# FFN tile stores moved to the ScalarE queue, and the final combine split into two pipelined halves

A Trainium2 kernel in raw Bass, reviewed for correctness before it was run.

## The reference

~~~python
import numpy as np
import jax
import jax.numpy as jnp
def _softmax(x, axis=-1):
    return jax.nn.softmax(x, axis=axis)
def _gelu(x):
    return jax.nn.gelu(x, approximate=True)
def _silu(x):
    return jax.nn.silu(x)
def _sigmoid(x):
    return jax.nn.sigmoid(x)
def _layernorm(x, axis=-1, eps=1e-05):
    m = jnp.mean(x, axis=axis, keepdims=True)
    v = jnp.var(x, axis=axis, keepdims=True)
    return (x - m) / jnp.sqrt(v + eps)
def _scatter_add(tgt, idx, src, axis=0):
    return tgt.at[idx].add(src)
def _segment_sum(src, seg, n):
    return jax.ops.segment_sum(src, seg, n)
kernel_name = 'mk_adj_ffn_d1_adj_r2_0b26ac'
def setup_inputs(seed: int=0):
    np.random.seed(seed)
    _w = jnp.asarray
    def _rec_inputs():
        import jax
        import jax.numpy as jnp
        _gk = jax.random.key(seed)
        x = -0.0002928 + 1 * jax.random.normal(jax.random.fold_in(_gk, 1), (8, 1024, 128), jnp.float32)
        _w = (1.0 + jnp.arange(1024, dtype=jnp.float32)) ** (-0.5)
        _w = _w / _w.mean()
        _pij = jnp.clip(0.0078125 * _w[:, None] * _w[None, :], 0.0, 1.0)
        _a = jax.random.uniform(jax.random.fold_in(_gk, 2), (8, 1024, 1024)) < _pij
        adj = _a.astype(jnp.int32)
        return (x, adj)
    x, adj = _rec_inputs()
    def _L0_gnn_setup():
        import jax, jax.numpy as jnp
        import numpy as np
        B, N, DIN, DOUT = (16, 512, 128, 128)
        NEG_SLOPE = 0.2
        key = jax.random.key(seed)
        k1, k2, k3, k4 = jax.random.split(key, 4)
        h = jax.random.normal(k1, (B, N, DIN), dtype=jnp.float32)
        adj_mask = jax.random.randint(k2, (B, N, N), 0, 2, dtype=jnp.int32)
        W = jax.random.normal(k3, (DOUT, DIN), dtype=jnp.float32) * (1.0 / np.sqrt(DIN))
        a = jax.random.normal(k4, (2 * DOUT,), dtype=jnp.float32) * (1.0 / np.sqrt(2 * DOUT))
        return {'h': h, 'adj_mask': adj_mask, 'W': W, 'a': a}
    _L0_gnn_all = _L0_gnn_setup()
    _L0_gnn_in = {k: v for k, v in _L0_gnn_all.items() if k in ('W', 'a')}
    del _L0_gnn_all
    def _L0_ffn_setup():
        import jax, jax.numpy as jnp
        import numpy as np
        B, S, D, F, E, K = (8, 1024, 128, 512, 8, 2)
        key = jax.random.key(seed)
        ks = jax.random.split(key, 10)
        s = 0.02
        return {'x': jax.random.normal(ks[0], (B, S, D), dtype=jnp.float32), 'Wr': jax.random.normal(ks[1], (D, E), dtype=jnp.float32) * s, 'W1s': jax.random.normal(ks[2], (D, F), dtype=jnp.float32) * s, 'b1s': jnp.zeros((F,), dtype=jnp.float32), 'W2s': jax.random.normal(ks[3], (F, D), dtype=jnp.float32) * s, 'b2s': jnp.zeros((D,), dtype=jnp.float32), 'W1p': jax.random.normal(ks[4], (E, D, F), dtype=jnp.float32) * s, 'b1p': jnp.zeros((E, F), dtype=jnp.float32), 'W2p': jax.random.normal(ks[5], (E, F, D), dtype=jnp.float32) * s, 'b2p': jnp.zeros((E, D), dtype=jnp.float32)}
    _L0_ffn_all = _L0_ffn_setup()
    _L0_ffn_in = {k: v for k, v in _L0_ffn_all.items() if k in ('Wr', 'W1s', 'b1s', 'W2s', 'b2s', 'W1p', 'b1p', 'W2p', 'b2p')}
    del _L0_ffn_all
    return {'x': x, 'adj': adj, 'L0_gnn_W': _L0_gnn_in['W'], 'L0_gnn_a': _L0_gnn_in['a'], 'L0_ffn_Wr': _L0_ffn_in['Wr'], 'L0_ffn_W1s': _L0_ffn_in['W1s'], 'L0_ffn_b1s': _L0_ffn_in['b1s'], 'L0_ffn_W2s': _L0_ffn_in['W2s'], 'L0_ffn_b2s': _L0_ffn_in['b2s'], 'L0_ffn_W1p': _L0_ffn_in['W1p'], 'L0_ffn_b1p': _L0_ffn_in['b1p'], 'L0_ffn_W2p': _L0_ffn_in['W2p'], 'L0_ffn_b2p': _L0_ffn_in['b2p']}
def reference(x, adj, L0_gnn_W, L0_gnn_a, L0_ffn_Wr, L0_ffn_W1s, L0_ffn_b1s, L0_ffn_W2s, L0_ffn_b2s, L0_ffn_W1p, L0_ffn_b1p, L0_ffn_W2p, L0_ffn_b2p):
    import jax
    import jax.numpy as jnp
    def _L0_gnn_ref(h, adj_mask, W, a):
        import jax, jax.numpy as jnp
        import numpy as np
        B, N, DIN, DOUT = (16, 512, 128, 128)
        NEG_SLOPE = 0.2
        Wh = jnp.einsum('bnd,od->bno', h, W)
        d = Wh.shape[-1]
        a1, a2 = (a[:d], a[d:])
        ei = Wh @ a1
        ej = Wh @ a2
        e = ei[:, :, None] + ej[:, None, :]
        e = jnp.where(e > 0, e, NEG_SLOPE * e)
        e = jnp.where(adj_mask == 0, -jnp.inf, e)
        alpha = jax.nn.softmax(e, axis=-1)
        alpha = jnp.where(jnp.isnan(alpha), 0.0, alpha)
        h_out = jnp.einsum('bij,bjo->bio', alpha, Wh)
        return h_out
    def _L0_ffn_ref(x, Wr, W1s, b1s, W2s, b2s, W1p, b1p, W2p, b2p):
        import jax, jax.numpy as jnp
        import numpy as np
        B, S, D, F, E, K = (8, 1024, 128, 512, 8, 2)
        gelu = lambda t: jax.nn.gelu(t, approximate=False)
        shared = gelu(x @ W1s + b1s) @ W2s + b2s
        rw = jax.nn.softmax(x @ Wr, axis=-1)
        topw, topi = jax.lax.top_k(rw, K)
        topw = topw / jnp.sum(topw, axis=-1, keepdims=True)
        mask = jnp.sum(jax.nn.one_hot(topi, E, dtype=topw.dtype) * topw[..., None], axis=-2)
        h = gelu(jnp.einsum('bsd,edf->bsef', x, W1p) + b1p)
        priv = jnp.einsum('bsef,efd->bsed', h, W2p) + b2p
        routed = jnp.einsum('bsed,bse->bsd', priv, mask)
        return shared + routed
    x = x + _L0_gnn_ref(_layernorm(x, axis=-1), adj, L0_gnn_W, L0_gnn_a)
    x = x + _L0_ffn_ref(_layernorm(x, axis=-1), L0_ffn_Wr, L0_ffn_W1s, L0_ffn_b1s, L0_ffn_W2s, L0_ffn_b2s, L0_ffn_W1p, L0_ffn_b1p, L0_ffn_W2p, L0_ffn_b2p)
    return x
_drawn_inputs = setup_inputs
def setup_inputs(seed=0):
    import zlib
    import numpy as np
    out = dict(_drawn_inputs(seed))
    spreads = {'L0_ffn_b1s': (0.0, 0.376),
     'L0_ffn_b2s': (0.0, 0.1),
     'L0_ffn_b1p': (0.0, 0.513),
     'L0_ffn_b2p': (0.0, 0.1)}
    factors = {}
    for name, (base, spread) in spreads.items():
        noise = np.random.default_rng([zlib.crc32(name.encode()), seed]).standard_normal(out[name].shape)
        drawn = base * np.exp(spread * noise) if base else spread * noise
        out[name] = jnp.asarray(drawn.astype(out[name].dtype))
    for name, factor in factors.items():
        out[name] = (out[name] * factor).astype(out[name].dtype)
    return out
~~~

## The kernel before

This version passed the check below.

Parts that the change does not touch are left out, as marked.

~~~python
from contextlib import ExitStack
import concourse.bass as bass
from concourse import mybir
F32 = mybir.dt.float32
F32R = mybir.dt.float32r
BF16 = mybir.dt.bfloat16
I32 = mybir.dt.int32
U32 = mybir.dt.uint32
ALU = mybir.AluOpType
ACT = mybir.ActivationFunctionType
AX = mybir.AxisListType.X
RMAX = bass.bass_isa.ReduceOp.max
P = 128
SLOPE = 0.2
EPS = 1e-5
TINY = 1e-30
HUGE = 3.0e38
def gnn_moe_layer(nc, x, adj, gnn_W, gnn_a, Wr, W1s, b1s, W2s, b2s, W1p, b1p, W2p, b2p, out):
    NB, N, D = x.shape
    F = W1s.shape[1]
    E = Wr.shape[1]
    NT = N // P
    NC = F // P
    H = 512
    NH = N // H
    T = 512
    TB = T // P
    TSH = T.bit_length() - 1
    GROUPS = [NB - 2, 2]
    assert D == P and N % H == 0 and sum(GROUPS) == NB and 2 * D + 2 * D <= H
    GT = [(2 * g * N - E) // T + E for g in GROUPS]
    REG = [g * N + T for g in GROUPS]
    GBASE = [0, E * REG[0] + T]
    SHARED = GBASE[1] + E * REG[1] + T
    ROWS = SHARED + NB * N
    ST = NB * N // T
    TILE0 = [0, GT[0] + ST]
    NTILES = GT[0] + ST + GT[1]
    COMB = T // P
    ROUNDS = NB * NT // COMB
    ROUNDS_A = GROUPS[0] * NT // COMB
    PAIRS = NTILES // 2 - 2
    COMB_PAIR = PAIRS - ROUNDS_A
    B_PAIR = (TILE0[1] - 4) // 2
    PART0 = [0, GT[0], TILE0[1], NTILES]
    assert NTILES % 2 == 0 and 2 * COMB_PAIR > GT[0] + 2
    GM = max(GT)
    ctx = ExitStack()
    with ctx:
        def sb(name, shape, dt):
            return ctx.enter_context(nc.sbuf_tensor(name, shape, dt))
        def sem(name):
            return ctx.enter_context(nc.semaphore(name))
        def sems(name, n=2):
            return [sem(f"{name}{i}") for i in range(n)]
        bank = [ctx.enter_context(nc.psum_tensor(f"bank{i}", [P, H], F32)) for i in range(8)]
        wsplit = nc.dram_tensor("wsplit", [E + 1, P, 2, 2 * F], F32, kind="Internal").ap()
        xrows = nc.dram_tensor("xrows", [ROWS, D], F32, kind="Internal").ap()
        yrows = [nc.dram_tensor(f"yrows{i}", [n * T, D], F32, kind="Internal").ap()
                 for i, n in enumerate((GT[0], ST, GT[1]))]
        ident = sb("ident", [P, P], F32)
        identb = sb("identb", [P, P], BF16)
# ... lines 63 to 81 left out
        NBR = (E + 1) * (NC + 1)
# ... lines 83 to 102 left out
        R = sb("R", [P, 2, N], F32)
        PT = sb("PT", [P, 2, N], F32)
# ... lines 105 to 156 left out
        yTs = over_masks(T)
        ys = over_masks(2, TB, D)
        g12 = over_masks(COMB, 2, D)
        gsh, oa, ob, ot = (over_masks(COMB, D) for _ in range(4))
        hh = sb("hh", [P, 2, NC, T], F32R)
        hl = sb("hl", [P, 2, NC, T], F32R)
# ... lines 163 to 170 left out
        yTp, xTp, yRp = (bank[4], bank[7]), bank[5], bank[6]
        s_zero, s_iota, s_const = sem("s_zero"), sem("s_iota"), sem("s_const")
        s_par, s_wt, s_wcopy, s_wirep = sem("s_par"), sem("s_wt"), sem("s_wcopy"), sem("s_wirep")
        s_brow, s_bT, s_btab = sem("s_brow"), sem("s_bT"), sem("s_btab")
        s_wraw, s_whi, s_wlo, s_wst = sems("s_wraw"), sem("s_whi"), sem("s_wlo"), sems("s_wst")
        s_x, s_adj, s_msk = sems("s_x"), sems("s_adj"), sem("s_msk")
        s_stat, s_lnsum, s_lnsq, s_var = sems("s_stat"), sems("s_lnsum"), sems("s_lnsq"), sems("s_var")
        s_vareps, s_rstd = sems("s_vareps"), sems("s_rstd")
        s_xn, s_xnt, s_xnT, s_Whp, s_Whc, s_ei = (sem(n) for n in ("s_xn", "s_xnt", "s_xnT", "s_Whp", "s_Whc", "s_ei"))
        s_mx, s_M, s_cM, s_BD, s_nB, s_E1, s_crow = (sem(n) for n in ("s_mx", "s_M", "s_cM", "s_BD", "s_nB", "s_E1", "s_crow"))
        s_mT, s_R, s_PT, s_at = sem("s_mT"), sem("s_R"), sem("s_PT"), sem("s_at")
        s_den, s_rden, s_res = sem("s_den"), sem("s_rden"), sem("s_res")
        s_xn2, s_xn2t, s_x2T, s_lg, s_route, s_mm = (sem(n) for n in ("s_xn2", "s_xn2t", "s_x2T", "s_lg", "s_route", "s_mm"))
        s_yslot = sem("s_yslot")
        s_oh, s_hit, s_gslot = sem("s_oh"), sem("s_hit"), sem("s_gslot")
        s_dm, s_ed, s_gate, s_rank, s_pos, s_slot = (sem(n) for n in ("s_dm", "s_ed", "s_gate", "s_rank", "s_pos", "s_slot"))
        s_carry, s_scat, s_shx = sem("s_carry"), sems("s_scat"), sems("s_shx")
        s_tstep, s_tab, s_tabS, s_tail = sem("s_tstep"), sem("s_tab"), sem("s_tabS"), sem("s_tail")
        s_xin, s_w1, s_w2 = sems("s_xin"), sems("s_w1"), sems("s_w2")
        s_xT, s_xh, s_xl, s_hp, s_hf, s_hh, s_hl = (sem(n) for n in ("s_xT", "s_xh", "s_xl", "s_hp", "s_hf", "s_hh", "s_hl"))
        s_yT, s_yTs, s_yR, s_ys, s_yst = sem("s_yT"), sem("s_yTs"), sem("s_yR"), sem("s_ys"), sems("s_yst")
        s_g, s_gsh, s_oa, s_ob, s_ot, s_out = sems("s_g", COMB), sem("s_gsh"), sem("s_oa"), sem("s_ob"), sem("s_ot"), sem("s_out")
        s_alone = sem("s_alone")
        block = ctx.enter_context(nc.Block())
        def stage1(eng, ahead, attend):
            def at(b):
                return b, b % 2, b // 2
            ahead(at(0))
            attend(at(0), None, at(1))
            attend(at(1), at(0), at(2))
            attend(at(2), at(1), at(3))
            with eng.Fori(1, NB // 2 - 1) as p:
                attend((2 * p + 1, 1, p), (2 * p, 0, p), (2 * p + 2, 0, p + 1))
                attend((2 * p + 2, 0, p + 1), (2 * p + 1, 1, p), (2 * p + 3, 1, p + 1))
            attend(at(NB - 1), at(NB - 2), None)
            attend(None, at(NB - 1), None)
        def stage2(step, loop):
            for k in range(4):
                step(k, k % 2)
            loop()
            for k in range(NTILES - 2, NTILES + 2):
                step(k, k % 2)
        def alone(eng):
            eng.sem_inc(s_alone, 1)
        def isint(v):
            return isinstance(v, int)
        @block.sync
        def _(sp):
            sp.dma_start(Wg[:, :], gnn_W).then_inc(s_par, 16)
            with nc.allow_non_contiguous_dma(reason="256 values once"):
                sp.dma_start(acol[:, :], gnn_a.rearrange("(k o) -> o k", k=2)).then_inc(s_par, 16)
            sp.dma_start(Wr_sb[:, :], Wr).then_inc(s_par, 16)
            def load_x(b, q, half):
                if not (isint(half) and half == 0):
                    sp.wait_ge(s_x[q], 16 * half)
                    alone(sp)
                sp.dma_start(res[:, bass.ds(b * NT, NT), :], x[b].rearrange("(t p) d -> p t d", p=P)).then_inc(s_x[q], 16)
            load_x(0, 0, 0)
            load_x(1, 1, 0)
# ... lines 230 to 233 left out
            sp.dma_start(brow[n1 + E:NBR, :], b2s.rearrange("(a p) -> a p", a=1)).then_inc(s_brow, 16)
            with sp.Fori(1, NB // 2) as h:
                load_x(2 * h, 0, h)
                load_x(2 * h + 1, 1, h)
            def raw_weights(e):
                if e >= 2:
                    sp.wait_ge(s_wlo, e - 1)
                src1, src2 = (W1p[e], W2p[e]) if e < E else (W1s, W2s)
                sp.dma_start(wraw[:, e % 2, 0, :], src1).then_inc(s_wraw[e % 2], 16)
                sp.dma_start(wraw[:, e % 2, 1, :].rearrange("p (c d) -> p c d", c=NC),
# ... lines 244 to 251 left out
            for g in range(2):
                r = GBASE[g] + E * REG[g]
                sp.dma_start(xrows[r:r + T, :].rearrange("(k p) d -> p k d", p=P), zrow[:, :, :]).then_inc(s_tail, 16)
            def store_x2(b, q, half):
                sp.wait_ge(s_xn2, b + 1)
                alone(sp)
                if not (isint(half) and half == 0):
                    sp.wait_ge(s_shx[q], 16 * half)
                    alone(sp)
                sp.dma_start(xrows[bass.ds(SHARED + b * N, N), :].rearrange("(t p) d -> p t d", p=P),
# ... lines 262 to 267 left out
            def tails(g):
                sp.wait_ge(s_tab, g + 1)
                for e in range(E):
                    r = sp.value_load(tab_tail[0:1, g, e:e + 1], min_val=0, max_val=ROWS - T)
                    sp.dma_start(xrows[bass.ds(r, T), :].rearrange("(k p) d -> p k d", p=P),
                                 zrow[:, :, :]).then_inc(s_tail, 16)
            def filled(g):
                for q in range(2):
                    sp.wait_ge(s_scat[q], 16 * 2 * NT * sum(GROUPS[:g + 1]) // 2)
                sp.wait_ge(s_tail, 16 * (2 + E * (g + 1)))
            def load_rows(k, r):
                if not (isint(k) and k < 2):
                    sp.wait_ge(s_xT, k - 1)
                    alone(sp)
                row = sp.value_load(tab_x[0:1, bass.ds(k, 1)], min_val=0, max_val=ROWS - T)
                sp.dma_start(xs[:, r, :, :], xrows[bass.ds(row, T), :].rearrange("(k p) d -> p k d", p=P)).then_inc(s_xin[r], 16)
            def load_w1(k, r):
                e = sp.value_load(tab_e[0:1, bass.ds(k, 1)], min_val=0, max_val=E)
                if not (isint(k) and k < 2):
                    sp.wait_ge(s_hp, NC * (k - 1))
                    alone(sp)
                sp.dma_start(w1[:, r, :].bitcast(F32), wsplit[e, :, 0, :]).then_inc(s_w1[r], 16)
                if not (isint(k) and k < 2):
                    sp.wait_ge(s_hf, NC * (k - 1))
                    alone(sp)
                sp.dma_start(b1[:, r, :], b1t[:, e, :]).then_inc(s_w1[r], 16)
            def load_w2(k, r):
                e = sp.value_load(tab_e[0:1, bass.ds(k, 1)], min_val=0, max_val=E)
                if not (isint(k) and k < 2):
                    sp.wait_ge(s_yT, k - 1)
                    alone(sp)
                sp.dma_start(w2[:, r, :].bitcast(F32), wsplit[e, :, 1, :]).then_inc(s_w2[r], 16)
                if not (isint(k) and k < 2):
                    sp.wait_ge(s_yTs, k - 1)
                    alone(sp)
                sp.dma_start(b2[:, r, :], b2t[:, bass.ds(e, 1)]).then_inc(s_w2[r], 16)
            def store_y(k, r, half, part):
                sp.wait_ge(s_ys, k + 1)
                alone(sp)
                if not (isint(half) and half == 0):
                    sp.wait_ge(s_yst[r], 16 * half)
                    alone(sp)
                sp.dma_start(yrows[part][bass.ds((k - PART0[part]) * T, T), :].rearrange("(k p) d -> p k d", p=P),
                             ys[:, r, :, :]).then_inc(s_yst[r], 16)
            def part_of(k):
                return sum(k >= p for p in PART0[1:3])
            def step(k, r):
                h = k // 2 if isint(k) else None
                if isint(k):
                    if k + 1 < NTILES:
                        load_w1(k + 1, 1 - r)
                    if k < NTILES:
                        load_w2(k, r)
                    if k + 2 < NTILES:
                        load_rows(k + 2, r)
                    if k >= 2:
                        store_y(k - 2, r, h - 1, part_of(k - 2))
            def shared_rows(c, stored):
                if not (isint(c) and c == 0):
                    sp.wait_ge(s_oa, c)
                    alone(sp)
                for r in range(2):
                    sp.wait_ge(s_yst[r], 16 * stored)
                    alone(sp)
                sp.dma_start(gsh[:, :, :], yrows[1][bass.ds(c * T, T), :].rearrange("(k p) d -> p k d", p=P)).then_inc(s_gsh, 16)
            def store_out(c):
                sp.wait_ge(s_ot, c + 1)
                alone(sp)
                sp.dma_start(out.rearrange("b n d -> (b n) d")[bass.ds(c * T, T), :].rearrange("(k p) d -> p k d", p=P),
                             ot[:, :, :]).then_inc(s_out, 16)
            tails(0)
            filled(0)
            sp.wait_ge(s_mT, NB * NT)
            sp.wait_ge(s_wst[0], 16 * (E // 2 + 1))
            sp.wait_ge(s_wst[1], 16 * (E // 2))
            sp.wait_ge(s_btab, 1)
            sp.wait_ge(s_tabS, 2)
            load_rows(0, 0)
            load_rows(1, 1)
            load_w1(0, 0)
            step(0, 0)
            step(1, 1)
            store_x2(NB - 2, 0, NB // 2 - 1)
            store_x2(NB - 1, 1, NB // 2 - 1)
            tails(1)
            def pair(m, comb, first):
                if comb:
                    shared_rows(m - COMB_PAIR, m)
                load_w1(2 * m + 3, 1)
                load_w2(2 * m + 2, 0)
                load_rows(2 * m + 4, 0)
                store_y(2 * m, 0, m, part_of(2 * first))
                load_w1(2 * m + 4, 0)
                load_w2(2 * m + 3, 1)
                load_rows(2 * m + 5, 1)
                store_y(2 * m + 1, 1, m, part_of(2 * first + 1))
                if comb and first > COMB_PAIR:
                    store_out(m - COMB_PAIR - 1)
            for q in range(2):
                sp.wait_ge(s_shx[q], 16 * (NB // 2))
            assert COMB_PAIR < B_PAIR < PAIRS
            edges = {0, 1, COMB_PAIR, COMB_PAIR + 1, B_PAIR, PAIRS}
            for p in PART0[1:3]:
                edges |= {p // 2, (p + 1) // 2}
            edges = sorted(edges)
            for lo, hi in zip(edges, edges[1:]):
                if lo == B_PAIR:
                    filled(1)
                if hi - lo == 1:
                    pair(lo, lo >= COMB_PAIR, lo)
                else:
                    with sp.Fori(lo, hi) as m:
                        pair(m, lo >= COMB_PAIR, lo)
            store_out(ROUNDS_A - 1)
            for k in range(NTILES - 2, NTILES + 2):
                step(k, k % 2)
            for c in range(ROUNDS_A, ROUNDS):
                shared_rows(c, NTILES // 2)
                store_out(c)
            sp.wait_ge(s_out, 16 * ROUNDS)
        @block.gpsimd
        def _(pool):
            pool.memset(ident[:, :], 0.0)
            pool.memset(identb[:, :], 0.0)
            pool.memset(before[:, :], 0.0)
            pool.memset(onesb[:, :], 1.0)
            pool.memset(onesf[:, :], 1.0)
            pool.memset(zero_e[:, :], 0.0)
            pool.memset(minus_half[:, :], -0.5)
            pool.memset(coefM[:, 0:1], -1.0)
            pool.memset(coefM[:, 1:2], -SLOPE)
            pool.memset(coefM[:, 2:3], SLOPE - 1.0)
# ... lines 400 to 415 left out
            pool.tensor_copy(iota_t[:, :, :], iota_ti[:, :, :]).then_inc(s_const, 1)
            s0, s1 = GT[0], GT[0] + ST
            pool.iota(tab_x[:, s0:s1], [[T, ST]], base=SHARED, channel_multiplier=0).then_inc(s_tabS, 1)
            pool.iota(tab_e[:, s0:s1], [[0, ST]], base=E, channel_multiplier=0).then_inc(s_tabS, 1)
            def load_adj(b, q, half):
                if not (isint(b) and b < 2):
                    pool.wait_ge(s_mT, NT * (b - 1))
                    pool.wait_ge(s_adj[q], 32 * half)
                for k in range(2):
                    pool.dma_start(adjm[:, q, k * NT // 2:(k + 1) * NT // 2, :],
# ... lines 426 to 433 left out
            def batch_max(b):
                pool.wait_ge(s_mx, b + 1)
                if not (isint(b) and b == 0):
                    pool.wait_ge(s_cM, b)
                alone(pool)
                pool.partition_all_reduce(Mb[:, :], mx[:, :], P, RMAX).then_inc(s_M, 1)
            def scatter(b, q):
                pool.wait_ge(s_slot, b + 1)
                pool.wait_ge(s_xn2, b + 1)
                alone(pool)
                for c in range(2):
                    for t in range(NT):
                        pool.indirect_dma_start(xrows, bass.IndirectOffsetOnAxis(ap=sslot[:, q, c, t:t + 1], axis=0),
                                                xn2[:, q, t, :], None).then_inc(s_scat[q], 16)
            def ahead(nxt):
                b, q, half = nxt
                rstd(0, b)
                batch_max(b)
            def attend(cur, fin, nxt):
                if nxt:
                    load_adj(*nxt)
                if fin:
                    rstd(1, fin[0])
                if nxt:
                    rstd(0, nxt[0])
                if nxt:
                    batch_max(nxt[0])
                if fin:
                    scatter(fin[0], fin[1])
            load_adj(0, 0, 0)
            stage1(pool, ahead, attend)
            def gather(c, part):
                for i in range(COMB):
                    if not (isint(c) and c == 0):
                        pool.wait_ge(s_ot, c)
                        pool.wait_ge(s_g[i], 32 * c)
                    alone(pool)
                    for ch in range(2):
                        pool.indirect_dma_start(g12[:, i, ch, :], None, yrows[part],
                                                bass.IndirectOffsetOnAxis(ap=gslot[:, ch, i:i + 1], axis=0)).then_inc(s_g[i], 16)
            def load_slots(c):
                if not (isint(c) and c == 0):
                    for i in range(COMB):
                        pool.wait_ge(s_g[i], 32 * c)
                pool.tensor_copy(gslot[:, :, :], slots[:, :, bass.ds(c * COMB, COMB)]).then_inc(s_gslot, 1)
                pool.wait_ge(s_gslot, c + 1)
            pool.wait_ge(s_yslot, 2)
            for r in range(2):
                pool.wait_ge(s_yst[r], 16 * ((GT[0] + 1 - r) // 2))
            load_slots(0)
            gather(0, 0)
            with pool.Fori(1, ROUNDS_A) as c:
                load_slots(c)
                gather(c, 0)
            for r in range(2):
                pool.wait_ge(s_yst[r], 16 * (NTILES // 2))
            with pool.Fori(ROUNDS_A, ROUNDS) as c:
                load_slots(c)
                gather(c, 2)
        @block.tensor
        def _(pe):
            pe.wait_ge(s_const, 1)
            pe.wait_ge(s_par, 48)
            pe.transpose(tp[0][:, 0:P], Wg[:, :], ident[:, :])
            pe.matmul(ws[:, 0:2], Wg[:, :], acol[:, :], start=True, stop=True).then_inc(s_wt, 1)
            pe.wait_ge(s_brow, 64)
            pe.transpose(tp[1][:, 0:NBR], brow[:, :], ident[0:NBR, 0:NBR]).then_inc(s_bT, 1)
            pe.wait_ge(s_wirep, 1)
            pe.wait_ge(s_btab, 1)
            def project(b, q):
# ... lines 504 to 513 left out
                for g in range(3):
# ... lines 515 to 522 left out
                    if g < 2:
                        pe.matmul(tp[g][:, :], wirep[:, :], xnT[:, g * H:(g + 1) * H], start=True, stop=True).then_inc(s_ei, 1)
            def mask_T(b, q, jt):
                n = NT * b + jt
# ... lines 527 to 553 left out
            def logits(b):
                pe.wait_ge(s_x2T, 2 * b + 2)
                pe.wait_ge(s_Whc, 3 * NB if isint(b) and b == NB - 1 else 3 * (b + 2))
                if not (isint(b) and b == 0):
                    pe.wait_ge(s_carry, b + 2 if isint(b) and b > GROUPS[0] else b + 1)
                for t in range(NT):
                    i = pe.matmul(lgp[:, t, :], x2T[:, t * P:(t + 1) * P], Wr_sb[:, :], start=True, stop=True)
# ... lines 561 to 592 left out
            def rows_T(k, r):
                pe.wait_ge(s_xin[r], 16 * (k // 2 + 1) if isint(k) else 16 * half_of[0])
                if not (isint(k) and k == 0):
                    pe.wait_ge(s_xl, k)
# ... lines 597 to 599 left out
            def up(k, r, c):
                if c == 0:
                    pe.wait_ge(s_w1[r], 32 * (k // 2 + 1) if isint(k) else 32 * half_of[1])
                    pe.wait_ge(s_xl, k + 1)
                if not (isint(k) and k == 0):
                    pe.wait_ge(s_hf, NC * (k - 1) + c + 1)
                f = slice(c * P, (c + 1) * P)
                split_product(hps[c][:, :], w1[:, r, f], w1[:, r, F:][:, f], xh[:, r, :], xl[:, r, :], True, True).then_inc(s_hp, 1)
            def down(k, r, c):
                pe.wait_ge(s_hl, NC * k + c + 1)
                if c == 0:
                    pe.wait_ge(s_w2[r], 32 * (k // 2 + 1) if isint(k) else 32 * half_of[2])
                    if not (isint(k) and k < 2):
                        pe.wait_ge(s_yTs, k - 1)
# ... lines 614 to 617 left out
            def rows_back(k):
                pe.wait_ge(s_yTs, k + 1)
                if not (isint(k) and k == 0):
                    pe.wait_ge(s_ys, k)
                for t in range(TB):
                    i = pe.transpose(yRp[:, t * P:(t + 1) * P], yTs[:, t * P:(t + 1) * P], ident[:, :])
                i.then_inc(s_yR, 1)
            half_of = [None, None, None]
            def step(k, r):
                static = isint(k)
                for c in range(NC):
# ... lines 629 to 634 left out
                    if not static or 1 <= k <= NTILES:
                        down(k - 1, 1 - r, c)
            def loop():
                with pe.Fori(1, PAIRS) as m:
                    half_of[:] = [m + 2, m + 2, m + 1]
# ... lines 640 to 647 left out
        def _(act):
# ... lines 649 to 725 left out
                    act.wait_ge(s_hp, NC * (k - 1))
                copy(xh[:, r, :], xTp[:, :]).then_inc(s_xh, 1)
            def gelu(k, r, c):
                act.wait_ge(s_hp, NC * k + c + 1)
                if not (isint(k) and NC * k + c < 2):
                    act.wait_ge(s_hl, NC * k + c - 1)
                act.activation(hf[:, c % 2, :], hps[c][:, :], ACT.Gelu, bias=b1[:, r, c:c + 1]).then_inc(s_hf, 1)
            def result(k, r):
                act.wait_ge(s_yT, k + 1)
                if not (isint(k) and k == 0):
                    act.wait_ge(s_yR, k)
                act.activation(yTs[:, :], yTp[r][:, :], ACT.Identity, bias=b2[:, r, :]).then_inc(s_yTs, 1)
            def rows_out(k, r, half):
                act.wait_ge(s_yR, k + 1)
                if not (isint(k) and k < 2):
                    act.wait_ge(s_yst[r], 16 * half)
                copy(ys[:, r, :, :], yRp[:, :].rearrange("p (t d) -> p t d", d=D)).then_inc(s_ys, 1)
            def step(k, r, half):
                static = isint(k)
                if not static or 2 <= k:
                    result(k - 2, r)
                for c in range(NC):
                    if not static or k < NTILES:
                        gelu(k, r, c)
                    if c == 1 and (not static or k + 1 < NTILES):
                        x_high(k + 1, 1 - r)
                    if c == 3 and (not static or k >= 2):
                        rows_out(k - 2, r, half - 1)
            def loop():
                with act.Fori(1, PAIRS) as m:
                    step(2 * m + 2, 0, m + 1)
                    step(2 * m + 3, 1, m + 1)
            x_high(0, 0)
            stage2(lambda k, r: step(k, r, k // 2), loop)
        @block.vector
        def _(dve):
            dve.wait_ge(s_const, 1)
            dve.wait_ge(s_zero, 1)
            dve.tensor_copy(carry[:, :], base[:, 0, :]).then_inc(s_carry, 1)
            def ln_stats(k, b, src):
                L = lnt[:, k]
                alone(dve)
                for t in range(NT):
                    i = dve.bn_stats(stat[:, k, t, :], src(t))
                i.then_inc(s_stat[k], 1)
                dve.wait_ge(s_stat[k], b + 1)
# ... lines 772 to 774 left out
                dve.wait_ge(s_lnsum[k], b + 1)
                dve.tensor_scalar(L[:, 5, :], L[:, 0, :], 0.5, None, ALU.mult)
                dve.tensor_tensor(L[:, 3, :], L[:, 1, :], L[:, 1, :], ALU.mult).then_inc(s_lnsq[k], 1)
                dve.wait_ge(s_lnsq[k], b + 1)
# ... lines 779 to 784 left out
            def rows(b):
                return lambda t: res[:, b * NT + t, :]
            def norm1_stats(b, q, half):
                dve.wait_ge(s_x[q], 16 * (half + 1))
                ln_stats(0, b, rows(b))
            def norm1(b):
                if not (isint(b) and b == 0):
                    dve.wait_ge(s_xnt, 2 * b)
                ln_apply(0, b, rows(b), lambda t: xn[:, t, :], s_xn)
            def mask(b, q, half):
                dve.wait_ge(s_adj[q], 32 * (half + 1))
                dve.tensor_scalar(adjm[:, q, :, :], adjm[:, q, :, :], 0.0, None, ALU.not_equal).then_inc(s_msk, 1)
            def factors(b, q):
                dve.wait_ge(s_Whc, 3 * b + 3)
# ... lines 799 to 802 left out
                if not (isint(b) and b == 0):
                    dve.wait_ge(s_E1, 2 * b)
                dve.tensor_scalar(cM[:, :], coefM[:, :], Mb[:, 0:1], None, ALU.mult).then_inc(s_cM, 1)
                dve.wait_ge(s_BD, b + 1)
                dve.tensor_scalar(nBc[:, q, :], Bc[:, q, :], -1.0, None, ALU.mult).then_inc(s_nB, 1)
                dve.wait_ge(s_E1, 2 * b + 2)
                dve.tensor_scalar(crow[:, q, :], crow[:, q, :], 1.0, None, ALU.min).then_inc(s_crow, 1)
            def soft(b, q, jt):
                n = NT * b + jt
# ... lines 812 to 832 left out
            def norm2_stats(b):
                dve.wait_ge(s_res, b + 1)
                ln_stats(1, b, rows(b))
            def norm2(b, q, half):
                if not (isint(half) and half == 0):
                    dve.wait_ge(s_scat[q], 16 * 2 * NT * half)
                    dve.wait_ge(s_shx[q], 16 * half)
                ln_apply(1, b, rows(b), lambda t: xn2[:, q, t, :], s_xn2)
            def over_e(v):
                return v.rearrange("p (t a) -> p t a", a=1).broadcast_to([P, NT, E])
            def route(b):
# ... lines 844 to 850 left out
                for c in range(2):
# ... lines 852 to 856 left out
                    if c == 0:
                        dve.tensor_tensor(oh[:, c, :, :], cand[:, :, :], over_e(first[:, :]), ALU.is_equal).then_inc(s_oh, 1)
                        dve.wait_ge(s_oh, 2 * b + 1)
                        link(dve.scalar_tensor_tensor(Ls[:, 1, :, :], oh[:, 0, :, :], -HUGE, Ls[:, 0, :, :], ALU.mult, ALU.add), 6)
                    else:
                        dve.tensor_tensor(oh[:, c, :, :], cand[:, :, :], over_e(first[:, :]), ALU.is_equal).then_inc(s_oh, 1)
                        dve.wait_ge(s_oh, 2 * b + 2)
                dve.tensor_tensor(mm[:, :, :], oh[:, 0, :, :], oh[:, 1, :, :], ALU.add).then_inc(s_mm, 1)
                dve.tensor_tensor(dm[:, :], m12[:, 1, :], m12[:, 0, :], ALU.subtract).then_inc(s_dm, 1)
            def queue(b, q):
                dve.wait_ge(s_ed, b + 1)
                dve.tensor_scalar(ed1[:, :], ed[:, :], 1.0, None, ALU.add).then_inc(s_gate, 1)
                dve.wait_ge(s_gate, 3 * b + 1)
                dve.reciprocal(gates[:, 0, bass.ds(b * NT, NT)], ed1[:, :]).then_inc(s_gate, 1)
                dve.wait_ge(s_gate, 3 * b + 2)
                dve.tensor_tensor(gates[:, 1, bass.ds(b * NT, NT)], ed[:, :], gates[:, 0, bass.ds(b * NT, NT)], ALU.mult).then_inc(s_gate, 1)
                dve.wait_ge(s_rank, b + 1)
                start = carry[:, :].rearrange("p (a e) -> p a e", a=1).broadcast_to([P, NT, E])
# ... lines 875 to 877 left out
                for c in range(2):
                    i = dve.tensor_tensor(hit[:, c, :, :], oh[:, c, :, :], pos[:, :, :], ALU.mult)
                i.then_inc(s_hit, 1)
                dve.wait_ge(s_hit, 2 * b + 1)
                dve.tensor_reduce(slotf[:, :, :], hit[:, :, :, :], AX, ALU.add).then_inc(s_hit, 1)
                dve.wait_ge(s_hit, 2 * b + 2)
                dve.tensor_copy(sslot[:, q, :, :], slotf[:, :, :])
                dve.tensor_copy(slotall[:, :, bass.ds(b * NT, NT)], slotf[:, :, :]).then_inc(s_slot, 1)
            def tables(g):
                n = GT[g]
                t0 = TILE0[g]
                steps = [(17 + 2 * E) * g]
                def link(i):
                    i.then_inc(s_tstep, 1)
                    steps[0] += 1
                    dve.wait_ge(s_tstep, steps[0])
                dve.wait_ge(s_carry, 1 + sum(GROUPS[:g + 1]) + g)
                rowc = carry[:, :]
                link(dve.tensor_copy(tab_tail[:, g, :], rowc))
# ... lines 897 to 910 left out
                link(dve.tensor_scalar(tab_x[:, t0:t0 + n], tv[:, 4, 0:n], float(GBASE[g] + E * REG[g]), None, ALU.min))
                dve.tensor_scalar(tab_e[:, t0:t0 + n], tv[:, 0, 0:n], float(E - 1), None, ALU.min).then_inc(s_tab, 1)
                dve.tensor_copy(carry[:, :], base[:, 1, :]).then_inc(s_carry, 1)
                u0, u1 = (sum(GROUPS[:i]) * NT for i in (g, g + 1))
# ... lines 915 to 917 left out
                for e in range(E):
                    link(dve.tensor_scalar(slotmv[:, 1, :, u0:u1], choice[:, :, u0:u1], float(e - E), cnt[:, 4, e:e + 1], ALU.is_equal, ALU.mult))
                    link(dve.tensor_tensor(slotmv[:, 0, :, u0:u1], slotmv[:, 0, :, u0:u1], slotmv[:, 1, :, u0:u1], ALU.add))
                dve.tensor_copy(slots[:, :, u0:u1], slotmv[:, 0, :, u0:u1]).then_inc(s_yslot, 1)
            def split_weights(e):
                dve.wait_ge(s_whi, e + 1)
# ... lines 924 to 967 left out
            def h_split(k, r, c):
                dve.wait_ge(s_hf, NC * k + c + 1)
                if c == 0 and not (isint(k) and k < 2):
                    dve.wait_ge(s_yT, k - 1)
                dve.tensor_copy(hh[:, r, c, :], hf[:, c % 2, :]).then_inc(s_hh, 1)
                dve.wait_ge(s_hh, NC * k + c + 1)
                dve.tensor_tensor(hl[:, r, c, :], hf[:, c % 2, :], hh[:, r, c, :].bitcast(F32), ALU.subtract).then_inc(s_hl, 1)
            def step(k, r):
                static = isint(k)
                for c in range(NC):
                    if not static or k < NTILES:
                        h_split(k, r, c)
                    if c == 1 and (not static or k + 1 < NTILES):
                        x_low(k + 1, 1 - r)
            def combine(c):
                dve.wait_ge(s_gsh, 16 * (c + 1))
                dve.tensor_tensor(oa[:, :, :], gsh[:, :, :], res[:, bass.ds(c * COMB, COMB), :], ALU.add).then_inc(s_oa, 1)
                dve.wait_ge(s_oa, c + 1)
                for i in range(COMB):
                    dve.wait_ge(s_g[i], 32 * (c + 1))
                    x = dve.scalar_tensor_tensor(ob[:, i, :], g12[:, i, 0, :], gates[:, 0, bass.ds(c * COMB + i, 1)],
                                                 oa[:, i, :], ALU.mult, ALU.add)
                x.then_inc(s_ob, 1)
                dve.wait_ge(s_ob, c + 1)
                if not (isint(c) and c == 0):
                    dve.wait_ge(s_out, 16 * c)
                for i in range(COMB):
                    x = dve.scalar_tensor_tensor(ot[:, i, :], g12[:, i, 1, :], gates[:, 1, bass.ds(c * COMB + i, 1)],
                                                 ob[:, i, :], ALU.mult, ALU.add)
                x.then_inc(s_ot, 1)
            def loop():
                with dve.Fori(1, COMB_PAIR) as m:
                    step(2 * m + 2, 0)
                    step(2 * m + 3, 1)
                step(2 * COMB_PAIR + 2, 0)
                step(2 * COMB_PAIR + 3, 1)
                combine(0)
                with dve.Fori(COMB_PAIR + 1, PAIRS) as m:
                    step(2 * m + 2, 0)
                    step(2 * m + 3, 1)
                    combine(m - COMB_PAIR)
            x_low(0, 0)
            stage2(step, loop)
            with dve.Fori(ROUNDS_A, ROUNDS) as c:
                combine(c)
_INS = ["x", "adj", "L0_gnn_W", "L0_gnn_a", "L0_ffn_Wr", "L0_ffn_W1s", "L0_ffn_b1s", "L0_ffn_W2s", "L0_ffn_b2s",
        "L0_ffn_W1p", "L0_ffn_b1p", "L0_ffn_W2p", "L0_ffn_b2p"]
def kernel(**inputs):
    import numpy as _np
    import concourse.bacc as _bacc
    from concourse import mybir as _mybir
    from concourse.bass_utils import run_bass_kernel_spmd as _run
    nc = _bacc.Bacc("TRN2", target_bir_lowering=False, num_devices=1)
    arrays, args = {}, []
    for name in _INS:
        a = _np.ascontiguousarray(inputs[name])
        arrays[f"in_{name}_dram"] = a
        args.append(nc.dram_tensor(f"in_{name}_dram", a.shape, _mybir.dt.from_np(a.dtype), kind="ExternalInput").ap())
    args.append(nc.dram_tensor("out_0_dram", inputs["x"].shape, _mybir.dt.float32, kind="ExternalOutput").ap())
    gnn_moe_layer(nc, *args)
    r = _run(nc, [arrays], core_ids=[0])
    return r.results[0]["out_0_dram"]
~~~

## The change

The change takes the store of each finished FFN tile off the SP queue and issues it from ScalarE right after the copy that fills `ys`, so SP only loads weights and rows and handles the combine's transfers. The gathers are regrouped by expert choice instead of by block, with one semaphore and one index buffer per choice. The combine becomes `combine_first` and `combine_second`, placed after the two steps of a pair, so a channel can be refilled while the other is still in use. The shared rows for the next round are fetched one round early, and SP and ScalarE share one list of loop segments.

~~~diff
--- before.py
+++ after.py
@@ -42,9 +42,13 @@
     PAIRS = NTILES // 2 - 2
     COMB_PAIR = PAIRS - ROUNDS_A
     B_PAIR = (TILE0[1] - 4) // 2
     PART0 = [0, GT[0], TILE0[1], NTILES]
-    assert NTILES % 2 == 0 and 2 * COMB_PAIR > GT[0] + 2
+    assert NTILES % 2 == 0 and 2 * COMB_PAIR > GT[0] + 2 and COMB_PAIR < B_PAIR < PAIRS
+    edges = {1, COMB_PAIR, COMB_PAIR + 1, B_PAIR, B_PAIR + 1, PAIRS}
+    for p in PART0[1:3]:
+        edges |= {p // 2, (p + 1) // 2}
+    edges = sorted(edges)
     GM = max(GT)
     ctx = ExitStack()
     with ctx:
         def sb(name, shape, dt):
@@ -181,16 +185,16 @@
         s_mT, s_R, s_PT, s_at = sem("s_mT"), sem("s_R"), sem("s_PT"), sem("s_at")
         s_den, s_rden, s_res = sem("s_den"), sem("s_rden"), sem("s_res")
         s_xn2, s_xn2t, s_x2T, s_lg, s_route, s_mm = (sem(n) for n in ("s_xn2", "s_xn2t", "s_x2T", "s_lg", "s_route", "s_mm"))
         s_yslot = sem("s_yslot")
-        s_oh, s_hit, s_gslot = sem("s_oh"), sem("s_hit"), sem("s_gslot")
+        s_oh, s_hit, s_gslot = sem("s_oh"), sem("s_hit"), sems("s_gslot")
         s_dm, s_ed, s_gate, s_rank, s_pos, s_slot = (sem(n) for n in ("s_dm", "s_ed", "s_gate", "s_rank", "s_pos", "s_slot"))
         s_carry, s_scat, s_shx = sem("s_carry"), sems("s_scat"), sems("s_shx")
         s_tstep, s_tab, s_tabS, s_tail = sem("s_tstep"), sem("s_tab"), sem("s_tabS"), sem("s_tail")
         s_xin, s_w1, s_w2 = sems("s_xin"), sems("s_w1"), sems("s_w2")
         s_xT, s_xh, s_xl, s_hp, s_hf, s_hh, s_hl = (sem(n) for n in ("s_xT", "s_xh", "s_xl", "s_hp", "s_hf", "s_hh", "s_hl"))
         s_yT, s_yTs, s_yR, s_ys, s_yst = sem("s_yT"), sem("s_yTs"), sem("s_yR"), sem("s_ys"), sems("s_yst")
-        s_g, s_gsh, s_oa, s_ob, s_ot, s_out = sems("s_g", COMB), sem("s_gsh"), sem("s_oa"), sem("s_ob"), sem("s_ot"), sem("s_out")
+        s_g, s_gsh, s_oa, s_ob, s_ot, s_out = sems("s_g"), sem("s_gsh"), sem("s_oa"), sem("s_ob"), sem("s_ot"), sem("s_out")
         s_alone = sem("s_alone")
         block = ctx.enter_context(nc.Block())
         def stage1(eng, ahead, attend):
             def at(b):
@@ -209,8 +213,17 @@
                 step(k, k % 2)
             loop()
             for k in range(NTILES - 2, NTILES + 2):
                 step(k, k % 2)
+        def pairs(eng, body):
+            for lo, hi in zip(edges, edges[1:]):
+                if hi - lo == 1:
+                    body(lo, lo)
+                else:
+                    with eng.Fori(lo, hi) as m:
+                        body(m, lo)
+        def part_of(k):
+            return sum(k >= p for p in PART0[1:3])
         def alone(eng):
             eng.sem_inc(s_alone, 1)
         def isint(v):
             return isinstance(v, int)
@@ -300,29 +313,15 @@
                 if not (isint(k) and k < 2):
                     sp.wait_ge(s_yTs, k - 1)
                     alone(sp)
                 sp.dma_start(b2[:, r, :], b2t[:, bass.ds(e, 1)]).then_inc(s_w2[r], 16)
-            def store_y(k, r, half, part):
-                sp.wait_ge(s_ys, k + 1)
-                alone(sp)
-                if not (isint(half) and half == 0):
-                    sp.wait_ge(s_yst[r], 16 * half)
-                    alone(sp)
-                sp.dma_start(yrows[part][bass.ds((k - PART0[part]) * T, T), :].rearrange("(k p) d -> p k d", p=P),
-                             ys[:, r, :, :]).then_inc(s_yst[r], 16)
-            def part_of(k):
-                return sum(k >= p for p in PART0[1:3])
             def step(k, r):
-                h = k // 2 if isint(k) else None
-                if isint(k):
-                    if k + 1 < NTILES:
-                        load_w1(k + 1, 1 - r)
-                    if k < NTILES:
-                        load_w2(k, r)
-                    if k + 2 < NTILES:
-                        load_rows(k + 2, r)
-                    if k >= 2:
-                        store_y(k - 2, r, h - 1, part_of(k - 2))
+                if k + 1 < NTILES:
+                    load_w1(k + 1, 1 - r)
+                if k < NTILES:
+                    load_w2(k, r)
+                if k + 2 < NTILES:
+                    load_rows(k + 2, r)
             def shared_rows(c, stored):
                 if not (isint(c) and c == 0):
                     sp.wait_ge(s_oa, c)
                     alone(sp)
@@ -349,42 +348,35 @@
             step(1, 1)
             store_x2(NB - 2, 0, NB // 2 - 1)
             store_x2(NB - 1, 1, NB // 2 - 1)
             tails(1)
-            def pair(m, comb, first):
-                if comb:
-                    shared_rows(m - COMB_PAIR, m)
+            def pair(m, first):
+                if first == COMB_PAIR:
+                    shared_rows(0, m)
+                if first == B_PAIR and isint(m):
+                    filled(1)
                 load_w1(2 * m + 3, 1)
                 load_w2(2 * m + 2, 0)
                 load_rows(2 * m + 4, 0)
-                store_y(2 * m, 0, m, part_of(2 * first))
+                if first > COMB_PAIR:
+                    store_out(m - COMB_PAIR - 1)
                 load_w1(2 * m + 4, 0)
                 load_w2(2 * m + 3, 1)
                 load_rows(2 * m + 5, 1)
-                store_y(2 * m + 1, 1, m, part_of(2 * first + 1))
-                if comb and first > COMB_PAIR:
-                    store_out(m - COMB_PAIR - 1)
+                if first >= COMB_PAIR:
+                    shared_rows(m - COMB_PAIR + 1, m)
             for q in range(2):
                 sp.wait_ge(s_shx[q], 16 * (NB // 2))
-            assert COMB_PAIR < B_PAIR < PAIRS
-            edges = {0, 1, COMB_PAIR, COMB_PAIR + 1, B_PAIR, PAIRS}
-            for p in PART0[1:3]:
-                edges |= {p // 2, (p + 1) // 2}
-            edges = sorted(edges)
-            for lo, hi in zip(edges, edges[1:]):
-                if lo == B_PAIR:
-                    filled(1)
-                if hi - lo == 1:
-                    pair(lo, lo >= COMB_PAIR, lo)
-                else:
-                    with sp.Fori(lo, hi) as m:
-                        pair(m, lo >= COMB_PAIR, lo)
+            step(2, 0)
+            step(3, 1)
+            pairs(sp, pair)
+            for k in range(NTILES - 2, NTILES):
+                step(k, k % 2)
             store_out(ROUNDS_A - 1)
-            for k in range(NTILES - 2, NTILES + 2):
-                step(k, k % 2)
             for c in range(ROUNDS_A, ROUNDS):
-                shared_rows(c, NTILES // 2)
                 store_out(c)
+                if c + 1 < ROUNDS:
+                    shared_rows(c + 1, NTILES // 2)
             sp.wait_ge(s_out, 16 * ROUNDS)
         @block.gpsimd
         def _(pool):
             pool.memset(ident[:, :], 0.0)
@@ -462,34 +454,27 @@
                     scatter(fin[0], fin[1])
             load_adj(0, 0, 0)
             stage1(pool, ahead, attend)
             def gather(c, part):
-                for i in range(COMB):
+                for ch in range(2):
                     if not (isint(c) and c == 0):
-                        pool.wait_ge(s_ot, c)
-                        pool.wait_ge(s_g[i], 32 * c)
+                        pool.wait_ge((s_ob, s_ot)[ch], c)
+                        pool.wait_ge(s_g[ch], 16 * COMB * c)
+                    pool.tensor_copy(gslot[:, ch, :], slots[:, ch, bass.ds(c * COMB, COMB)]).then_inc(s_gslot[ch], 1)
+                    pool.wait_ge(s_gslot[ch], c + 1)
                     alone(pool)
-                    for ch in range(2):
+                    for i in range(COMB):
                         pool.indirect_dma_start(g12[:, i, ch, :], None, yrows[part],
-                                                bass.IndirectOffsetOnAxis(ap=gslot[:, ch, i:i + 1], axis=0)).then_inc(s_g[i], 16)
-            def load_slots(c):
-                if not (isint(c) and c == 0):
-                    for i in range(COMB):
-                        pool.wait_ge(s_g[i], 32 * c)
-                pool.tensor_copy(gslot[:, :, :], slots[:, :, bass.ds(c * COMB, COMB)]).then_inc(s_gslot, 1)
-                pool.wait_ge(s_gslot, c + 1)
+                                                bass.IndirectOffsetOnAxis(ap=gslot[:, ch, i:i + 1], axis=0)).then_inc(s_g[ch], 16)
             pool.wait_ge(s_yslot, 2)
             for r in range(2):
                 pool.wait_ge(s_yst[r], 16 * ((GT[0] + 1 - r) // 2))
-            load_slots(0)
             gather(0, 0)
             with pool.Fori(1, ROUNDS_A) as c:
-                load_slots(c)
                 gather(c, 0)
             for r in range(2):
                 pool.wait_ge(s_yst[r], 16 * (NTILES // 2))
             with pool.Fori(ROUNDS_A, ROUNDS) as c:
-                load_slots(c)
                 gather(c, 2)
         @block.tensor
         def _(pe):
             pe.wait_ge(s_const, 1)
@@ -734,14 +719,18 @@
                 act.wait_ge(s_yT, k + 1)
                 if not (isint(k) and k == 0):
                     act.wait_ge(s_yR, k)
                 act.activation(yTs[:, :], yTp[r][:, :], ACT.Identity, bias=b2[:, r, :]).then_inc(s_yTs, 1)
-            def rows_out(k, r, half):
+            def rows_out(k, r, half, part):
                 act.wait_ge(s_yR, k + 1)
                 if not (isint(k) and k < 2):
                     act.wait_ge(s_yst[r], 16 * half)
                 copy(ys[:, r, :, :], yRp[:, :].rearrange("p (t d) -> p t d", d=D)).then_inc(s_ys, 1)
-            def step(k, r, half):
+                act.wait_ge(s_ys, k + 1)
+                alone(act)
+                act.dma_start(yrows[part][bass.ds((k - PART0[part]) * T, T), :].rearrange("(k p) d -> p k d", p=P),
+                              ys[:, r, :, :]).then_inc(s_yst[r], 16)
+            def step(k, r, half, part=None):
                 static = isint(k)
                 if not static or 2 <= k:
                     result(k - 2, r)
                 for c in range(NC):
@@ -749,15 +738,14 @@
                         gelu(k, r, c)
                     if c == 1 and (not static or k + 1 < NTILES):
                         x_high(k + 1, 1 - r)
                     if c == 3 and (not static or k >= 2):
-                        rows_out(k - 2, r, half - 1)
-            def loop():
-                with act.Fori(1, PAIRS) as m:
-                    step(2 * m + 2, 0, m + 1)
-                    step(2 * m + 3, 1, m + 1)
+                        rows_out(k - 2, r, half - 1, part_of(k - 2) if static else part)
+            def pair(m, first):
+                step(2 * m + 2, 0, m + 1, part_of(2 * first))
+                step(2 * m + 3, 1, m + 1, part_of(2 * first + 1))
             x_high(0, 0)
-            stage2(lambda k, r: step(k, r, k // 2), loop)
+            stage2(lambda k, r: step(k, r, k // 2), lambda: pairs(act, pair))
         @block.vector
         def _(dve):
             dve.wait_ge(s_const, 1)
             dve.wait_ge(s_zero, 1)
@@ -978,39 +966,44 @@
                     if not static or k < NTILES:
                         h_split(k, r, c)
                     if c == 1 and (not static or k + 1 < NTILES):
                         x_low(k + 1, 1 - r)
-            def combine(c):
+            def combine_first(c):
                 dve.wait_ge(s_gsh, 16 * (c + 1))
                 dve.tensor_tensor(oa[:, :, :], gsh[:, :, :], res[:, bass.ds(c * COMB, COMB), :], ALU.add).then_inc(s_oa, 1)
                 dve.wait_ge(s_oa, c + 1)
+                dve.wait_ge(s_g[0], 16 * COMB * (c + 1))
                 for i in range(COMB):
-                    dve.wait_ge(s_g[i], 32 * (c + 1))
                     x = dve.scalar_tensor_tensor(ob[:, i, :], g12[:, i, 0, :], gates[:, 0, bass.ds(c * COMB + i, 1)],
                                                  oa[:, i, :], ALU.mult, ALU.add)
                 x.then_inc(s_ob, 1)
+            def combine_second(c):
                 dve.wait_ge(s_ob, c + 1)
+                dve.wait_ge(s_g[1], 16 * COMB * (c + 1))
                 if not (isint(c) and c == 0):
                     dve.wait_ge(s_out, 16 * c)
                 for i in range(COMB):
                     x = dve.scalar_tensor_tensor(ot[:, i, :], g12[:, i, 1, :], gates[:, 1, bass.ds(c * COMB + i, 1)],
                                                  ob[:, i, :], ALU.mult, ALU.add)
                 x.then_inc(s_ot, 1)
+            def pair(m, combine):
+                step(2 * m + 2, 0)
+                if combine:
+                    combine_first(m - COMB_PAIR)
+                step(2 * m + 3, 1)
+                if combine:
+                    combine_second(m - COMB_PAIR)
             def loop():
                 with dve.Fori(1, COMB_PAIR) as m:
-                    step(2 * m + 2, 0)
-                    step(2 * m + 3, 1)
-                step(2 * COMB_PAIR + 2, 0)
-                step(2 * COMB_PAIR + 3, 1)
-                combine(0)
+                    pair(m, False)
+                pair(COMB_PAIR, True)
                 with dve.Fori(COMB_PAIR + 1, PAIRS) as m:
-                    step(2 * m + 2, 0)
-                    step(2 * m + 3, 1)
-                    combine(m - COMB_PAIR)
+                    pair(m, True)
             x_low(0, 0)
             stage2(step, loop)
             with dve.Fori(ROUNDS_A, ROUNDS) as c:
-                combine(c)
+                combine_first(c)
+                combine_second(c)
 _INS = ["x", "adj", "L0_gnn_W", "L0_gnn_a", "L0_ffn_Wr", "L0_ffn_W1s", "L0_ffn_b1s", "L0_ffn_W2s", "L0_ffn_b2s",
         "L0_ffn_W1p", "L0_ffn_b1p", "L0_ffn_W2p", "L0_ffn_b2p"]
 def kernel(**inputs):
     import numpy as _np
~~~

## The check

The check is the build for the chip, then a run in the instruction-level simulator with its race detector on. The run must end, and the outputs must be finite and agree with the reference within bounds. The ways it can end:

A. it passes
B. a data race: two accesses to the same memory (SBUF, PSUM or DRAM) that nothing orders, a PSUM bank conflict among them
C. a semaphore race: a wait that different increments can meet, or an increment or clear that is not ordered with a wait and can change what the wait sees
D. deadlock or hang: instructions wait on each other for ever, whether the build finds the cycle, the simulator stops, or the run times out
E. NaN or inf turns up in an output or on the way
F. wrong values: finite, but they differ from the reference by more than the check allows
G. a read of memory that was never written or still holds another tile's data, or an access out of bounds
H. the build refuses the kernel: no space, an operand or instruction that the hardware rules do not allow, or a check of the builder such as low-precision accumulation
I. the chip stops the program with an error

## The review, before the run

Constants: GT=[31,15], ST=16, NTILES=62, PART0=[0,31,47,62], PAIRS=29, COMB_PAIR=17, B_PAIR=21, ROUNDS_A=12, ROUNDS=16. The edges are 1,15,16,17,18,21,22,23,24,29. The loops are therefore 1–14, 18–20 and 24–28, and all other pairs are static.

**Tile stores on ScalarE.**
- `rows_out` waits `s_yst[r] >= 16*half` before it refills `ys[:, r]`. It waits `s_ys >= k+1` on its own copy before the DMA. One store per `r` is in flight, so partial DMA increments cannot satisfy a later threshold.
- Tile 2m+1 waits 16·m, which matches the m earlier odd tiles.
- Parts: pair 15 stores tiles 30 and 31 (parts 0 and 1), and pair 23 stores 46 and 47 (parts 1 and 2). Both pairs are static. Every loop stays within one part, with non-negative row offsets.
- Static steps 2, 3 and 60–63 cover tiles 0, 1 and 58–61, so all 62 are stored.

**SP loads.**
- `step(2)` and `step(3)` replace old pair 0. Pairs 1–28 reach w1 60, w2 59 and rows 61. Steps 60 and 61 finish w1 61, w2 60 and w2 61.
- `filled(1)` runs in static pair 21, before `load_rows(47)`, the first group-B tile.
- Each load keeps its own wait (`s_xT`, `s_hp`, `s_hf`, `s_yT`, `s_yTs`), so none relied on the removed `store_y`.

**Shared rows.**
- Pair 17 loads rounds 0 and 1; pair m then loads round m−16, up to 12. The tail loads 13–15.
- Round c needs tile 31+c. For c=1 that is tile 32, which needs `s_yst[0] >= 272`; the wait is 16·17=272. Later rounds have slack.
- `gsh` is overwritten only after `s_oa >= c`, and that increment sits on the instruction that reads it.

**Gathers.**
- Four DMAs raise `s_g[ch]` by 64 per round, and waits are at 64·c or 64·(c+1), so all four must land.
- Channel 0 of `g12` is refilled after `s_ob >= c`, channel 1 after `s_ot >= c`. Each is raised after that channel's last read.
- `gslot[:, ch, :]` is rewritten only after that channel's previous gathers finish. The two halves are disjoint bytes.
- Pool waits 256 and 240 on `s_yst` before reading part 0, and 496 on both before part 2. These cover tiles 0–30 and all 62.

**Least trusted: `ob`.** Formerly every gather waited on `s_ot`, which indirectly ordered `ot`'s reads of `ob` before the next write. Channel 0 now waits only on `s_ob`, so that chain is gone.

The reader and the next writer are both on VectorE. `combine_first(c)` first issues the `oa` add and waits `s_oa >= c+1`. That add follows `combine_second(c-1)` on the same in-order engine, so its completion covers the earlier reads. The kernel already relies on this, since only the last of four instructions raises `s_ob` or `s_ot`. `oa` is safe because `combine_second(c-1)` waits `s_ob >= c`. `ot` is guarded by `s_out`.

**Deadlock.**
- `combine_first(m-17)` needs shared rows that SP issues at the end of pair m−1, or at the start of pair 17.
- By then SP has already issued w1 through 2m+2, w2 through 2m+1 and rows through 2m+3, which is what VectorE's step 2m+2 needs.
- `shared_rows(0, 17)` needs tiles through 33, that is ScalarE step 35, which is ahead of the VectorE block.
- `store_out(m-18)` waits for a combine in pair m−1, and the only output store which that combine waits for is the earlier `store_out(m-19)`.
- In the tail, gather 12 needs all tiles, and SP has issued all loads by then. `store_out(11)` precedes `combine_second(12)`'s need of `s_out >= 192`.

**Build and numerics.** The DMA page in the Trainium skill allows hardware descriptor generation from ScalarE's queue as well as SP's. The store has the same shape as before. One semaphore fewer is used overall. Arithmetic order is unchanged, and no new buffer is read unwritten.

Chances: A 86, B 5, C 2, D 3, E 0.5, F 1, G 1, H 1, I 0.5.

Forecast: A

## The result

The version passed the check.

## An earlier try

An earlier version of this change deadlocked:

~~~text
DeadlockException: Deadlock detected!
simulate(): machine quiescent with 5 timeline(s) still parked — deadlock:
  core 0 I-2614: parked on SemWait { wait: SyncWait { sync_type: semaphore, id: 196, ant_name: Some("s_yst0"), wait_mode: sem_ge_imm, wait_value: Some(256), wait_reg: None }, receive_overhead_ns: 8 }
  core 0 I-4234: parked on SemWait { wait: SyncWait { sync_type: semaphore, id: 182, ant_name: Some("s_w11"), wait_mode: sem_ge_imm, wait_value: Some(64), wait_reg: None }, receive_overhead_ns: 12 }
  core 0 I-5011: parked on SemWait { wait: SyncWait { sync_type: semaphore, id: 188, ant_name: Some("s_hp"), wait_mode: sem_ge_imm, wait_value: Some(13), wait_reg: None }, receive_overhead_ns: 4 }
  core 0 I-639: parked on SemWait { wait: SyncWait { sync_type: semaphore, id: 188, ant_name: Some("s_hp"), wait_mode: sem_ge_reg, wait_value: None, wait_reg: Some("SP_tmp_636") }, receive_overhead_ns: 0 }
  core 0 I-7326: parked on SemWait { wait: SyncWait { sync_type: semaphore, id: 189, ant_name: Some("s_hf"), wait_mode: sem_ge_imm, wait_value: Some(13), wait_reg: None }, receive_overhead_ns: 11 }
  Core 0: PE waits for SP, SP waits for PE.
[cut]
~~~

From that version to this one:

~~~diff
--- before.py
+++ after.py
@@ -360,18 +360,20 @@
                 if first > COMB_PAIR:
                     store_out(m - COMB_PAIR - 1)
                 load_w1(2 * m + 4, 0)
                 load_w2(2 * m + 3, 1)
                 load_rows(2 * m + 5, 1)
                 if first >= COMB_PAIR:
                     shared_rows(m - COMB_PAIR + 1, m)
             for q in range(2):
                 sp.wait_ge(s_shx[q], 16 * (NB // 2))
+            step(2, 0)
+            step(3, 1)
             pairs(sp, pair)
             for k in range(NTILES - 2, NTILES):
                 step(k, k % 2)
             store_out(ROUNDS_A - 1)
             for c in range(ROUNDS_A, ROUNDS):
                 store_out(c)
                 if c + 1 < ROUNDS:
                     shared_rows(c + 1, NTILES // 2)
             sp.wait_ge(s_out, 16 * ROUNDS)
~~~

## Why

The riskiest place is SP's start-up. The shared `edges` list begins at 1, so SP no longer runs pair 0. The lines `step(2, 0)` and `step(3, 1)` before `pairs(sp, pair)` do its loads instead: w1 for tiles 3 and 4, w2 for tiles 2 and 3, rows for tiles 4 and 5.

The earlier try lacked only these two lines and hung.
- In SP's code order, `load_w1(0, 0)`, `step(0, 0)` and `step(1, 1)` had issued w1 for tiles 0 to 2. The next load was `load_w1(2 * m + 3, 1)` at m = 1, which is tile 5.
- That load waits for `s_hp` at NC*(k-1) = 4*4 = 16. The trace shows SP parked on `s_hp` against a register and does not print the value; 16 is counted from the code.
- PE was parked on `s_w11` at 64. From `32 * (k // 2 + 1)` with r = 1, that is tile 3, whose w1 no line had issued.
- Tiles 0 to 2 give `s_hp` 12. ScalarE's wait for 13 on `s_hp` and VectorE's wait for 13 on `s_hf` are both tile 3.
- GpSimd's wait for 256 on `s_yst0` stands before its first gather and needs 16 even tiles stored.
- So SP waited for PE's products of tile 3, and PE waited for a load that SP's code had skipped. The trace says the same: "PE waits for SP, SP waits for PE."

At the other end, pair 28 reaches w1 60, w2 59 and rows 61, and the calls for 60 and 61 issue the rest.

**Tile stores.** On ScalarE, `act.wait_ge(s_ys, k + 1)` holds the DMA until the copy into `ys` has finished. `act.wait_ge(s_yst[r], 16 * half)` holds the copy until the previous store from that slot has landed. Without the first wait the DMA could read `ys` early (not run). The pairs that straddle two parts, 15 and 23, are static, so `part_of` is evaluated for each tile. A loop across such an edge would have used the wrong part (not run).

**Shared rows.** Rounds 1 to 12 are now fetched at the end of pairs 17 to 28, each behind a lower `s_yst` wait than before. Round 1 is fetched at the end of pair 17 and reads tile 32. `s_yst[0]` must be 16*17 = 272, which is exactly 17 even tiles, the last of them tile 32. The assertion `2 * COMB_PAIR > GT[0] + 2` is 34 > 33 here. A COMB_PAIR of 16 would have asked for only 256 and left tile 32 uncovered (not run); the assertion refuses it.

**Gathers.** `s_g[ch]` rises by 64 per round, and the waits are whole multiples of 64, so no partial count can meet them. `g12` channel 0 is refilled after `s_ob` and channel 1 after `s_ot`. `gslot[:, ch, :]` is rewritten only after that channel's earlier gathers have landed.

**`ob`.** Channel 0 no longer waits on `s_ot`. Before writing `ob`, `combine_first(c)` waits on `s_oa`, raised by an add that comes after `combine_second(c-1)` in VectorE's stream. The run with the race detector accepted this.

The evidence does not isolate these last four places. In the runs printed here, only the two start-up lines were tried absent. The pass shows that the rest held together in the runs made, while which line is necessary rests on counting. Whether the change is faster is not shown.

## On a chip

The pass does not show how ScalarE's activations fare now that the same queue waits on `s_ys` and issues the tile stores; the DMA page of the Trainium skill supports issuing them there, but no chip run is shown. That VectorE has finished reading `ob` when the later add raises `s_oa` rests on the code's program order and the simulator's race detector.

## The review in hindsight

The forecast was right. The step on which the earlier try bears most was "`step(2)` and `step(3)` replace old pair 0", followed by the count "Pairs 1–28 reach w1 60, w2 59 and rows 61". That is the place where the earlier try hung, and the review closed it by naming the replacement and counting where the loads end.

No fault is shown in that step, but the weighting can be questioned. The review named `ob` as the least trusted place, while the start-up loads got a single sentence and its deadlock section began at pair 17, where the combine starts. Had it asked what follows without those two lines, it would have met `load_w1(5)` waiting for `s_hp` at 16 with only 12 within reach. The pass agrees with the review's argument for `ob` but does not test it separately.

## What to carry to other kernels

When several engines are moved onto one shared list of loop segments, list for each engine which tiles its prologue, its segments and its tail cover, and check that no tile is missing. A single skipped load can hang every engine: the loader's next load waits for work that needs the missing one. When a fetch is moved a round earlier, recompute its wait for every round it moves, because the old slack may be gone.
